# A change to a kernel

A Trainium2 kernel in raw Bass. Each change is traced through the code before it is run; then its result is given, and at the end why.

## The inputs

From the reference program:

~~~python
kernel_name = 'mk_prb_d1_jaxref_r8_17d34e'
~~~

The reference program's inputs, by name, type and shape:

~~~text
L0_attn_hidden_states: float32 [1, 1024, 256]
L0_attn_Wq: float32 [256, 256]
L0_attn_Wk: float32 [256, 256]
L0_attn_Wv: float32 [256, 256]
L0_attn_Wo: float32 [256, 256]
L0_attn_splat_positions: float32 [16, 8, 16]
L0_attn_splat_directions: float32 [16, 8, 16]
L0_attn_splat_log_scales: float32 [16, 8]
L0_attn_splat_log_amplitudes: float32 [16, 8]
L0_attn_directional_strength: float32 []
L0_attn_position_sensitivity: float32 []
L0_attn_gsa_strength: float32 []
L0_ffn_input_ids: int32 [4, 128]
L0_ffn_gate_w: float32 [16, 256]
L0_ffn_gate_b: float32 [16]
L0_ffn_W1: float32 [16, 176, 256]
L0_ffn_W3: float32 [16, 176, 256]
L0_ffn_W2: float32 [16, 256, 176]
L0_ffn_Ws1: float32 [176, 256]
L0_ffn_Ws3: float32 [176, 256]
L0_ffn_Ws2: float32 [256, 176]
~~~

## The kernel

This version passes the check below. Parts that the changes do not touch are left out, as marked.

~~~python
from contextlib import ExitStack
import concourse.bass as bass
from concourse import mybir
def bass_splat_attention_moe_layer(nc, x, wqkvo, positions, directions, log_scales, log_amplitudes,
                                   strength, sensitivity, gsa_gate, gate_w, gate_b,
                                   w13, w2, ws13, ws2, out):
    f32, bf16, u32 = mybir.dt.float32, mybir.dt.bfloat16, mybir.dt.uint32
    ALU, ACT, AX = mybir.AluOpType, mybir.ActivationFunctionType, mybir.AxisListType
    T, D = x.shape
    P = 128
    NT = T // P
    KD = D // P
    H, NS, HD = 16, 8, 16
    E, I, CAP = 16, 176, 128
    I2 = I // 2
    CH = 512
    NC = T // CH
    TC = CH // P
    GH = 2
# ... lines 20 to 26 stand in the diff
    KS = KR + 2
    NEG = -1.0e30
    DUMP = E * CAP
    EPS = 1e-5
    SAFE = 40.0
    xn_d = nc.dram_tensor("xn_scratch", (T, D), f32).ap()
    ids_d = nc.dram_tensor("ids_scratch", (DUMP + 2 * T, 1), u32).ap()
    ye_d = nc.dram_tensor("ye_scratch", (E * CAP, D), f32).ap()
    parts_d = [nc.dram_tensor(f"parts_scratch{n}", (H, SPL, HD, T), bf16).ap() for n in range(4)]
    gap_d = nc.dram_tensor("gap_scratch", (NG, 2, GH, T), bf16).ap()
    ctx = ExitStack()
    with ctx:
        def sb(name, shape, dt):
            return ctx.enter_context(nc.sbuf_tensor(name, shape, dt))
        def sem(name):
            return ctx.enter_context(nc.semaphore(name))
        acc = sb("acc", [P, NT, D], f32)
        xn = sb("xn", [P, NT, D], f32)
        xnT = sb("xnT", [P, KD, T], f32)
        wt = sb("wt", [P, 4, KD, D], f32)
        v_all = sb("v_all", [P, NT, D], f32)
        v_st = sb("v_st", [P, 2, NT, GH, 2 * HD], f32)
        stage = [sb(f"stage{n}", [KS, 2, GH, T], bf16) for n in range(4)]
        qs, ks, fq, fk = stage
# ... lines 51 to 57 left out
        feat = arena_o[:, :, :].rearrange("p (s m) t -> p s m t", s=2)
        probs = arena_p[:, :, :].rearrange("p (v s) (h n) -> p v s h n", v=2, h=GH)
        GW = GH * HD
        o_nat = arena_o[:, :, :].rearrange("p a t -> p (a t)")[:, 0:NT * (D + GW)].rearrange("p (n d) -> p n d", d=D + GW)
        oT = rest_
        gath = split[:, :, :, :, :].rearrange("p a b c t -> p (a b c t)").bitcast(f32)[:, 0:2 * NT * D] \
            .rearrange("p (k n d) -> p k n d", k=2, n=NT)
        w13_sb = sb("w13_sb", [P, EG, KD, 2 * I], f32)
        w2_sb = sb("w2_sb", [I2, EG, 2, D], f32)
        xe = sb("xe", [P, EG, D], f32)
        xeT = sb("xeT", [P, KD, P], f32)
        th = sb("th", [P, I], f32)
        h1 = sb("h1", [P, I], f32)
        hh = sb("hh", [P, I], f32)
# ... lines 72 to 77 stand in the diff
        mx = sb("mx", [P, 2, GH, TC, 2], f32)
        mneg = sb("mneg", [P, 2, GH, TC], f32)
        mhl = sb("mhl", [P, 2, 2, GH * TC], bf16)
        mT = sb("mT", [2 * GH * TC, 2, P], bf16)
        ident = sb("ident", [P, P], f32)
        ident_b = sb("ident_b", [P, P], bf16)
        mask_t = sb("mask_t", [P, P], bf16)
        mask_n = sb("mask_n", [P, P], bf16)
# ... lines 86 to 96 left out
        par = sb("par", [P, 26], f32)
# ... lines 98 to 102 left out
        own_hl = sb("own_hl", [P, 2, GH, NT], bf16)
        own_T = sb("own_T", [2 * GH * NT, P], bf16)
# ... lines 105 to 120 left out
        ids_cur = sb("ids_cur", [P, EG, 1], u32)
        ps = ctx.enter_context(nc.psum_tensor("ps", [P, 8, CH], f32))
        psb = ps[:, :, :].rearrange("p b n -> p (b n)").bitcast(bf16).rearrange("p (b n) -> p b n", b=8)
        par_in, wqk_in, wvo_in, gate_in, ws_in = (sem(n) for n in ("par_in", "wqk_in", "wvo_in", "gate_in", "ws_in"))
        consts = sem("consts")
        dve_step, pool_step = sem("dve_step"), sem("pool_step")
        x_in = [sem(f"x_in{n}") for n in range(NC)]
# ... lines 128 to 134 stand in the diff
        parts_out = [sem(f"parts_out{n}") for n in range(8)]
        qk_in = [sem(f"qk_in{n}") for n in range(2)]
        f_in = [sem(f"f_in{n}") for n in range(2)]
        aux_full, aux_free = sem("aux_full"), sem("aux_free")
        std_ready, std_exp, gsa_ready, gsa_exp = sem("std_ready"), sem("std_exp"), sem("gsa_ready"), sem("gsa_exp")
        acc_full, acc_free, acc_one = sem("acc_full"), sem("acc_free"), sem("acc_one")
        o_ready = sem("o_ready")
        shift_in = [sem(f"shift_in{n}") for n in range(NC)]
        v_ready, mhl_ready = sem("v_ready"), sem("mhl_ready")
        xe_in = [sem(f"xe_in{n}") for n in range(EG)]
        w_in = [sem(f"w_in{n}") for n in range(EG)]
        th_ready = sem("th_ready")
        ye_out = [sem(f"ye_out{n}") for n in range(EG)]
        gath_in = [sem(f"gath_in{n}") for n in range(NT)]
        y_out = sem("y_out")
        ident_ready, block_ready = sem("ident_ready"), sem("block_ready")
        second_rest, second_part = sem("second_rest"), sem("second_part")
        zeros_out, wide_ready = sem("zeros_out"), sem("wide_ready")
        own_in, own_plain, own_plain_read, own_full, own_read = (
            sem(n) for n in ("own_in", "own_plain", "own_plain_read", "own_full", "own_read"))
        own_step = sem("own_step")
        own_split, own_turned, own_rows, own_out = (sem(n) for n in ("own_split", "own_turned", "own_rows", "own_out"))
        block = ctx.enter_context(nc.Block())
        PRO = [("xnT", (k, tq)) for tq in range(NC) for k in range(KD)]
        PRO += [("proj", (0, 0, tc)) for tc in range(NC)] + [("gate", 0)]
        PRO += [("proj", (1, 0, tc)) for tc in range(NC)] + [("par", 0)]
        PRO += [("proj", (s, 1, tc)) for s in range(2) for tc in range(NC)]
# ... lines 162 to 175 stand in the diff
        max0 = [("max2", (h,)) for h in range(GH)] + [("max", (h, it, 0)) for h in range(GH) for it in range(2, TC)]
        max1 = [("max", (h, it, pc)) for h in range(GH) for it in range(TC, NT) for pc in range(2)]
        def spread(tasks, first, last):
            return [(first + (last + 1 - first) * n // len(tasks), t) for n, t in enumerate(tasks)]
        def slotted(*lists):
            slots = [[] for _ in range(NSLOT)]
            for entries in lists:
# ... lines 183 to 203 stand in the diff
        assert NPRE % AB == 0 and N1 % AB == 0
        before2, at = {}, NPRE + NH * N1
        for g in range(NH, NG):
            before2[g] = at
            at += len(banked(PLAN2[g]))
        before2[NG] = at
        def place(g, task, phase):
            if phase == 0:
                n = PRE.index(task)
                return 5 + n % AB, n + 1
            if phase == 1:
                n = banked(PLAN1).index(task)
                return 5 + n % AB, g * N1 + (NPRE + n + 1)
            n = before2[g] + (END if g == NG else banked(PLAN2[g])).index(task)
            return 5 + n % AB, n + 1
# ... lines 219 to 228 left out
        def _(pool):
            steps = [0]
            def link(ins):
                steps[0] += 1
                ins.then_inc(pool_step, 1)
                pool.wait_ge(pool_step, steps[0])
# ... lines 235 to 286 left out
            def values(g):
                src = v_all[:, :, bass.ds(g * (GH * HD), GH * HD)].rearrange("p n (h d) -> p n h d", h=GH)
                dst = v_st[:, bass.ds(g % 2, 1), :, :, 0:HD].rearrange("p o n h d -> p (o n) h d")
                nc.gpsimd.tensor_copy(dst, src).then_inc(v_ready, 1)
            def gather(g, f, first):
                if not first:
                    pool.wait_ge(aux_full, place(g - 1, ("xT", f), 1)[1])
                    pool.wait_ge(xe_in[f], 16 * g)
                nc.gpsimd.tensor_copy(ids_cur[:, f, :], ids_sb[:, bass.ds(g * EG + f, 1)]).then_inc(pool_ids, 1)
                pool.wait_ge(pool_ids, g * EG + (f + 1))
                pool.nop(nofuse=True)
                nc.gpsimd.indirect_dma_start(
                    out=xe[:, f, :], out_offset=None, in_=xn_d[:, :],
# ... lines 300 to 306 stand in the diff
                for f in range(EG):
                    gather(g, f, False)
                pool.wait_ge(acc_full, g * NC)
                values(g + 1)
            for f in range(EG):
                pool.wait_ge(ye_out[f], 16 * NH)
            for g in range(NH, NG - 1):
                for n in range({NH: NT}.get(g, 0)):
# ... lines 315 to 325 left out
        def _(sp):
            w_v = wqkvo.rearrange("w (k p) d -> p w k d", p=P)
            for n in range(NC):
                sp.dma_start(acc[:, n * TC:(n + 1) * TC, :],
                             x[n * CH:(n + 1) * CH, :].rearrange("(n p) d -> p n d", p=P)).then_inc(x_in[n], 16)
            for w in range(2):
# ... lines 332 to 337 stand in the diff
                n, m = SPLIT_ORDER[at]
                sp.wait_ge(parts_ready, at + 1)
                for s in range(SPL):
                    slot = s if n % 2 == 0 else SPL - 1 - s
                    if n < 2:
                        dst = parts_d[n][m * NS:(m + 1) * NS, slot, :, :]
                    else:
                        dst = parts_d[n][:, slot, m * NS:(m + 1) * NS, :]
                    sp.dma_start(dst, split[:, n, s, m, :]).then_inc(parts_out[at], 16)
# ... lines 347 to 354 left out
            def load_f(g, pr):
                load_rows(g, pr, 2, f_in[pr])
                load_rows(g, pr, 3, f_in[pr])
                sp.dma_start(fq[KR:KS, pr, :, :], gap_d[bass.ds(g, 1), :, :, :].rearrange("o s h t -> (o s) h t")).then_inc(f_in[pr], 16)
            def shift_rows(g, ic, pr, phase):
                sp.wait_ge(aux_free, place(g, ("shift", ic), phase)[1])
                for hl in range(2):
                    for h in range(GH):
                        row = (hl * GH + h) * TC
                        sp.dma_start(qs[KR + hl:KR + hl + 1, pr, h, ic * CH:(ic + 1) * CH],
                                     mT[row:row + TC, ic, :]).then_inc(shift_in[ic], 16)
            parts_to_dram(0)
            parts_to_dram(1)
            for at in range(2):
# ... lines 369 to 377 stand in the diff
                parts_to_dram(at)
            for at in range(2, 8):
                sp.wait_ge(parts_out[at], 16 * SPL)
# ... lines 381 to 383 left out
            with sp.If(needed > 0):
                with sp.Fori(0, NG) as g:
# ... lines 386 to 389 left out
                    sp.wait_ge(own_rows, g + 1)
                    sp.nop(nofuse=True)
                    sp.dma_start(gap_d[bass.ds(g, 1), :, :, :].rearrange("o s h (i t) -> (o s h i) t", t=P),
                                 own_T[:, :]).then_inc(own_out, 16)
                    sp.wait_ge(own_out, (g + 1) * 16)
                    sp.nop(nofuse=True)
# ... lines 396 to 401 stand in the diff
            def expert_in(g, f):
                sp.dma_start(w13_sb[:, f, :, :], w13[bass.ds(g * EG + f, 1), :, :]
                             .rearrange("o (k p) i -> p (o k) i", p=P)).then_inc(w_in[f], 16)
                sp.dma_start(w2_sb[:, f, :, :], w2[bass.ds(g * EG + f, 1), :, :]
                             .rearrange("o (k p) d -> p (o k) d", p=I2)).then_inc(w_in[f], 16)
            def body(g, pr, phase):
                if phase == 1 or g < NG - 1:
                    sp.wait_ge(acc_full, g * NC)
                    load_qk(g + 1, 1 - pr)
                    load_f(g + 1, 1 - pr)
                if phase == 1:
                    for f in range(EG):
# ... lines 414 to 424 stand in the diff
                        shift_rows(g, ic, 1 - pr, phase)
            with sp.Fori(0, NH // 2 - 1) as it:
                body(it * 2, 0, 1)
                body(it * 2 + 1, 1, 1)
            body(NH - 2, 0, 1)
            body(NH - 1, 1, 1)
            for g in range(NH, NG):
                body(g, g % 2, 2)
            for g, n in ((NG - 1, 0), (NG - 1, 2), (NG, TC), (NG, TC + 2)):
                sp.wait_ge(aux_free, place(g, ("out", (n, 2 if n < TC else 1)), 2)[1])
                sp.dma_start(out[n * P:(n + 2) * P, :].rearrange("(n p) d -> p n d", p=P), acc[:, n:n + 2, :]).then_inc(y_out, 16)
            sp.wait_ge(y_out, 16 * 4)
        @block.scalar
        def _(act):
            A = nc.scalar.activation
# ... lines 440 to 449 left out
            def bank_ready(n):
                act.wait_ge(pro_full, n + 1)
                return ps[:, n % PB, :]
            def evacuate(n):
                kind, a = PRO[n]
                b = bank_ready(n)
                if kind == "xnT":
                    k, tq = a
                    A(xnT[:, k, tq * CH:(tq + 1) * CH], b, ACT.Copy).then_inc(pro_act, 1)
                elif kind == "proj":
                    s, m, tc = a
                    A(qkT[:, s, m, tc * CH:(tc + 1) * CH], b, ACT.Copy).then_inc(pro_act, 1)
                elif kind == "feat":
# ... lines 463 to 470 stand in the diff
                if n < 2:
                    act.wait_ge(pro_act, reads[PRO.index(("proj", (n, m, 1)))][1])
                else:
                    act.wait_ge(features, n - 1)
                A(split[:, n, 0, m, :], src, ACT.Copy, scale=factor(n, m)).then_inc(first_part, 1)
            def part1(at):
                n, m = SPLIT_ORDER[at]
                act.wait_ge(second_rest, at + 1)
                A(split[:, n, 1, m, :], rest_[:, at % 2, :], ACT.Copy).then_inc(second_part, 1)
            def square(s, m):
                act.wait_ge(pro_act, reads[PRO.index(("proj", (s, m, 1)))][1])
                A(sq[s][:, m, :], qkT[:, s, m, :], ACT.Square).then_inc(squares, 1)
            tasks = [n for n, (k, _) in enumerate(PRO) if READER[k] == "act"]
# ... lines 484 to 512 left out
            for n in tasks[12:16]:
                evacuate(n)
            part1(2)
            part1(3)
            for n in tasks[16:20]:
# ... lines 518 to 531 stand in the diff
                    for turn in range(4):
                        var, s = divmod(turn, 2)
                        ready, done = (std_ready, std_exp) if var == 0 else (gsa_ready, gsa_exp)
                        off, _ = shape_of(ic, jb + s)
                        act.wait_ge(ready, g * (2 * NP) + (2 * p + s + 1))
                        A(probs[:, var, s, :, off:CH], ps[:, 1 + 2 * s:3 + 2 * s, off:CH], ACT.Exp).then_inc(done, 1)
                        for t in plan[4 * p + turn]:
                            if t[0] == "gu":
                                bank, count = place(g, t, phase)
                                act.wait_ge(aux_full, count)
                                A(th[:, :], ps[:, bank, 0:I], ACT.Tanh, scale=0.5).then_inc(th_ready, 1)
            with act.Fori(0, NH) as g:
                body(g, PLAN1, 1)
            for g in range(NH, NG):
                body(g, PLAN2[g], 2)
        @block.tensor
        def _(pe):
            M = nc.tensor.matmul
            pe.wait_ge(ident_ready, 1)
# ... lines 551 to 561 stand in the diff
                    for i in range(TC):
                        t = tq * TC + i
                        pe.wait_ge(xn_ready, t + 1)
                        last = nc.tensor.transpose(b[:, i * P:(i + 1) * P], xn[:, t, k * P:(k + 1) * P], ident[:, :])
                elif kind == "par":
                    pe.wait_ge(gw_ready, 1)
                    for w in range(3):
                        nc.tensor.transpose(b[:, w * P:(w + 1) * P], gwide[:, w, :], ident[:, :])
                    last = nc.tensor.transpose(b[0:1, 3 * P:4 * P], BND, ident[:, :])
                elif kind == "gate":
                    pe.wait_ge(gate_in, 32)
                    pe.wait_ge(pro_act, KD * NC)
                    for t in range(NT):
                        for k in range(KD):
                            last = M(b[:, t * E:(t + 1) * E], xnT[:, k, t * P:(t + 1) * P], gw_sb[:, k, :],
                                     start=k == 0, stop=k == KD - 1)
                elif kind == "proj":
# ... lines 579 to 581 left out
                    for k in range(KD):
                        last = M(b, wt[:, s, k, m * P:(m + 1) * P], xnT[:, k, tc * CH:(tc + 1) * CH],
                                 start=k == 0, stop=k == KD - 1)
                elif kind == "feat":
# ... lines 586 to 588 left out
                    for m in range(KD):
                        half = slice(64 * m, 64 * m + 64)
                        cols = slice(tc * CH, (tc + 1) * CH)
                        if w == 0:
                            M(b[half, :], gT[:, 0, half], sq[s][:, m, cols], start=True, stop=False)
                            last = M(b[half, :], gT[:, 1, half], qkT[:, s, m, cols], start=False, stop=True)
                        else:
                            last = M(b[half, :], gT[:, 2, half], qkT[:, s, m, cols], start=True, stop=True)
                elif kind == "cum":
                    pe.wait_ge(ohs_ready, 1)
                    pe.wait_ge(consts, 1)
                    M(b[:, 0:NT * E], upper[:, :], ohs[:, :, :].rearrange("p n e -> p (n e)"), start=True, stop=False)
                    for t in range(NT - 1):
# ... lines 602 to 607 stand in the diff
                        for k in range(KD):
# ... lines 609 to 614 stand in the diff
                    return
                bank, count = place(g, t, phase)
                b = ps[:, bank, :]
                if not isinstance(count, int) or count > AB:
                    pe.wait_ge(aux_free, count - AB)
                if kind == "max2":
                    for it in range(2):
                        n0, n1 = it * P, it * 2 * P + P
                        M(b[:, n0:n1], qs[0:KR, pr, a[0], it * P:(it + 1) * P], ks[0:KR, pr, a[0], 0:(it + 1) * P],
                          start=True, stop=False)
                        ins = M(b[:, n1 - P:n1], ident_b[:, :], mask_n[:, :], start=False, stop=True)
                elif kind == "max":
                    h, it, pc = a
                    n0, n1 = pc * CH, min((it + 1) * P, (pc + 1) * CH)
                    diag = n1 == (it + 1) * P
                    lhs = qs[0:KR, pr, h, it * P:(it + 1) * P]
                    ins = M(b[:, 0:n1 - n0], lhs, ks[0:KR, pr, h, n0:n1], start=True, stop=not diag)
                    if diag:
                        ins = M(b[:, n1 - n0 - P:n1 - n0], ident_b[:, :], mask_n[:, :], start=False, stop=True)
                elif kind == "shift":
                    pe.wait_ge(mhl_ready, (g + 1) * NC + (a + 1))
                    ins = nc.tensor.transpose(psb[0:2 * GH * TC, bank, 0:P],
                                              mhl[:, a, :, :].rearrange("p s c -> p (s c)"), ident_b[:, :])
                elif kind == "xT":
                    pe.wait_ge(xe_in[a], (g + 1) * 16)
# ... lines 640 to 654 stand in the diff
                        ins = nc.tensor.transpose(b[0:I2, c * P:(c + 1) * P], hh[:, c * I2:(c + 1) * I2], ident[:, :])
# ... lines 656 to 662 stand in the diff
                        ins = nc.tensor.transpose(b[:, i * P:(i + 1) * P], pv_sb[:, i * P:(i + 1) * P], ident[:, :])
                elif kind == "rows":
                    k, tq = a
                    pe.wait_ge(o_ready, NH * NC + 1 if k == 0 else NG * NC + tq)
                    for i in range(TC):
                        ins = nc.tensor.transpose(b[:, i * P:(i + 1) * P], o_nat[:, tq * TC + i, GW + k * P:GW + (k + 1) * P], ident[:, :])
                else:
                    n, k = a
                    for rows in (("rows", (0, 0)), ("rows", (0, 1))) if k == 0 else (("rows", (1, 0 if n < TC else 1)),):
                        at = NH if k == 0 else NG - 1 if n < TC else NG
                        pe.wait_ge(aux_free, place(at, rows, 2)[1])
                    if k:
                        pe.wait_ge(aux_free, place(NH, ("rows", (0, 1)), 2)[1])
                    ks_ = (0, 1) if k == 2 else (k,)
                    for i in range(2):
                        for kk in ks_:
                            ins = M(b[:, i * D:(i + 1) * D], oT[:, kk, (n + i) * P:(n + i + 1) * P], wt[:, 3, kk, :],
# ... lines 680 to 687 stand in the diff
                with pe.Fori(0, NG) as g:
                    pe.wait_ge(own_in, (g + 1) * (16 * 12))
                    for n in range(GH * NT):
                        h, it = divmod(n, NT)
                        cols = [(pc, pc * CH, min((it + 1) * P, (pc + 1) * CH)) for pc in range(it // TC + 1)]
# ... lines 693 to 714 stand in the diff
                if s == 0 and jb == 0:
                    pe.wait_ge(shift_in[ic], (g + 1) * 64)
                before = g * (2 * NP) + (2 * (p - 1) + s + 1)
                if not isinstance(before, int) or before > 0:
                    pe.wait_ge(gsa_exp, before)
                for h in range(GH):
                    b = ps[:, 1 + 2 * s + h, :]
                    ins = M(b[:, off:CH], ks[:, pr, h, (jb + s) * P:(jb + s + 1) * P],
                            qs[:, pr, h, ic * CH + off:(ic + 1) * CH], start=True, stop=not diag)
                    if diag:
                        ins = M(b[:, off:off + P], ident_b[:, :], mask_t[:, :], start=False, stop=True)
                ins.then_inc(std_ready, 1)
            def splat(g, pr, p, s):
                ic, jb = PAIRS[p]
                off, _ = shape_of(ic, jb + s)
                pe.wait_ge(std_exp, g * (2 * NP) + (2 * p + s + 1))
                for h in range(GH):
                    ins = M(ps[:, 1 + 2 * s + h, off:CH], fk[:, pr, h, (jb + s) * P:(jb + s + 1) * P],
# ... lines 733 to 735 left out
            def pv(g, pr, p, s):
                ic, jb = PAIRS[p]
                off, _ = shape_of(ic, jb + s)
# ... lines 739 to 743 left out
                for var in range(2):
                    for h in range(GH):
                        c = 2 * HD * (var * GH + h)
                        ins = M(ps[c:c + 2 * HD, 0, off:CH], v_st[:, pr, jb + s, h, :],
# ... lines 748 to 750 left out
            def body(g, pr, plan, phase, half):
                nxt = half + pr
                last = phase == 2 and g == NG - 1
# ... lines 754 to 759 left out
                for p in range(NP):
# ... lines 761 to 765 left out
                    for s in range(2):
                        pv(g, pr, p, s)
                        if p + 1 < NP:
                            std(g, pr, p + 1, s)
                        elif not last:
                            if s == 0:
                                pe.wait_ge(qk_in[1 - pr], (nxt + 1) * 96)
# ... lines 773 to 778 stand in the diff
                body(it * 2, 0, PLAN1, 1, it)
                body(it * 2 + 1, 1, PLAN1, 1, it)
            for g in range(NH, NG):
                body(g, g % 2, PLAN2[g], 2, g // 2)
            for t in END:
                aux(NG, t, 2, 0)
        @block.vector
        def _(dve):
            V = nc.vector
            steps, base = [0], [0]
            def link(ins):
                steps[0] += 1
                ins.then_inc(dve_step, 1)
                dve.wait_ge(dve_step, base[0] + steps[0])
            def tt(out, a, b, op):
                return V.tensor_tensor(out, a, b, op)
# ... lines 795 to 881 left out
            V.tensor_copy(gT[:, :, :].rearrange("p w c -> p (w c)"), ps[:, PRO.index(("par", 0)) % PB, 0:3 * P]).then_inc(pro_dve, 1)
# ... lines 883 to 901 left out
            def slots():
# ... lines 903 to 905 left out
                dve.wait_ge(pro_dve, 3)
                link(tt(G[8], G[7], iota_s[:, :, :], ALU.add))
                for k in range(2):
# ... lines 909 to 913 left out
                    tt(R[9], R[2 + k], R[5], ALU.mult)
                    tt(R[10], R[7], R[8], ALU.mult)
                    link(tt(R[11], R[7], dump[:, k, :], ALU.subtract))
                    tt(pairw[:, k, :], R[9], R[8], ALU.mult)
                    V.tensor_copy(gidx[:, k, :], R[10])
# ... lines 919 to 924 stand in the diff
            for s in range(2):
                dve.wait_ge(pro_act, reads[PRO.index(("feat", (s, 1, 1)))][1])
                gs, dr = feat[:, s, 0, :], feat[:, s, 1, :]
                if s == 0:
# ... lines 929 to 934 stand in the diff
                third_of(5 + 2 * s)
            dve.wait_ge(wide_ready, 1)
            needed = dve.value_load(wide[0:1, 0:1], min_val=0, max_val=1)
            with dve.If(needed > 0):
                V.memset(own_mx[:, :, :, :], 0.0).then_inc(own_read, 1)
# ... lines 940 to 946 stand in the diff
                        dve.wait_ge(own_plain, g * (GH * NT) + (n + 1))
                        V.reduce_max(own_mx[:, 0, h, it:it + 1], both[:, 0:(it + 1) * P], AX.X).then_inc(own_plain_read, 1)
                        dve.wait_ge(own_full, g * (GH * NT) + (n + 1))
                        V.reduce_max(own_mx[:, 1, h, it:it + 1], both[:, 0:(it + 1) * P], AX.X).then_inc(own_read, 1)
                    dve.wait_ge(own_plain_read, g * (GH * NT) + GH * NT)
                    dve.wait_ge(own_read, g * (GH * NT) + (GH * NT + 1))
                    tt(own_mx[:, 2, :, :], own_mx[:, 0, :, :], own_mx[:, 1, :, :], ALU.subtract).then_inc(own_step, 1)
                    dve.wait_ge(own_step, g * 2 + 1)
                    V.tensor_copy(own_hl[:, 0, :, :], own_mx[:, 2, :, :]).then_inc(own_step, 1)
# ... lines 956 to 962 stand in the diff
                kind, a = t
                if kind == "add":
                    k, n = a
                    dve.wait_ge(gath_in[n], 32)
                    link(V.scalar_tensor_tensor(out=acc[:, n, :], in0=gath[:, k, n, :], scalar=pairw[:, k, n:n + 1],
                                                in1=acc[:, n, :], op0=ALU.mult, op1=ALU.add))
                    return
                bank, count = place(g, t, phase)
                b = ps[:, bank, :]
                dve.wait_ge(aux_full, count)
                if kind == "max2":
                    V.reduce_max(mx[:, 0, a[0], 0, 0:1], b[:, 0:P], AX.X)
                    V.reduce_max(mx[:, 0, a[0], 1, 0:1], b[:, P:3 * P], AX.X).then_inc(aux_free, 1)
                elif kind == "max":
                    h, it, pc = a
                    n0, n1 = pc * CH, min((it + 1) * P, (pc + 1) * CH)
                    V.reduce_max(mx[:, it // TC, h, it % TC, pc:pc + 1], b[:, 0:n1 - n0], AX.X).then_inc(aux_free, 1)
                    if t == max0[-1] or t == max1[-1]:
# ... lines 981 to 989 left out
                        tt(mhl[:, ic, 1, :], m32, mhl[:, ic, 0, :], ALU.subtract).then_inc(mhl_ready, 1)
                elif kind == "shift":
                    if phase:
                        dve.wait_ge(shift_in[a], (g + 1) * 64)
                    V.tensor_copy(mT[:, a, :], psb[0:2 * GH * TC, bank, 0:P]).then_inc(aux_free, 1)
# ... lines 995 to 1015 stand in the diff
                    link(tt(recw[:, :, :], rec[:, :, :], blendw[:, :].unsqueeze(1).to_broadcast((P, TC, 4)), ALU.mult))
                    tt(onv[:, :, :, :], o4[:, :, :, 0:HD], recw[:, :, :].unsqueeze(3).to_broadcast((P, TC, 4, HD)), ALU.mult).then_inc(aux_free, 1)
                    dve.wait_ge(aux_free, count)
                    col = g * GW if a == 1 else g * GW + GW
                    dst = o_nat[:, a * TC:(a + 1) * TC, bass.ds(col, GW)].rearrange("p n (h d) -> p n h d", h=GH)
                    tt(dst, onv[:, :, 0:2, :], onv[:, :, 2:4, :], ALU.add).then_inc(o_ready, 1)
                elif kind == "rows":
                    k, tq = a
                    V.tensor_copy(oT[:, k, tq * CH:(tq + 1) * CH], b).then_inc(aux_free, 1)
                else:
                    n, k = a
                    dst = acc[:, n:n + 2, :].rearrange("p n d -> p (n d)")
                    tt(dst, b, dst, ALU.add).then_inc(aux_free, 1)
                    dve.wait_ge(aux_free, count)
# ... lines 1030 to 1037 stand in the diff
                for n in range(NSLOT):
                    if n == 0:
                        evac(g, 1)
                    if n == 8:
                        evac(g, 0)
                    for t in plan[n]:
                        aux(g, t, phase)
# ... lines 1045 to 1098 left out
~~~

## The check

Each version is built for the chip and then run in the instruction-level simulator with its race detector on. The run must end, and the outputs must be finite and agree with the reference within bounds. A version can fail by a data race, a semaphore race, a deadlock, NaN or inf, wrong values, a read of memory that it has not written, or a refusal by the build. The simulator fills memory that was never written with NaN and refuses most reads of bytes that still belong to an earlier tile.

## Change 1, to the kernel above

~~~diff
--- before.py
+++ after.py
@@ -20,7 +20,6 @@
     NG = H // GH
     NH = NG // 2
     EG = E // NH
-    SG = NT // NH
     SPL = 3
     RUNS = [(0, 0, 3, 0), (3, 0, 2, 1), (5, 0, 1, 2)]
     KR = HD * 6
@@ -72,6 +71,9 @@
         hT = sb("hT", [I2, 2, P], f32)
         ye = sb("ye", [P, EG, D], f32)
         pv_sb = sb("pv_sb", [P, CH], f32)
+        ye_flat = ye[:, :, :].rearrange("p f d -> p (f d)")
+        sth, shh = [ye_flat[:, 2 * I * n:2 * I * (n + 1)].rearrange("p (s i) -> p s i", s=2) for n in range(2)]
+        shT = pv_sb[0:I2, :].rearrange("p (s c t) -> p s c t", s=2, c=2)
         rec = sb("rec", [P, TC, 4], f32)
         recw = sb("recw", [P, TC, 4], f32)
         onv = sb("onv", [P, TC, 4, HD], f32)
@@ -128,7 +130,7 @@
         pool_ids = sem("pool_ids")
         norm_ready, norm_root, var_ready, var_root = sem("norm_ready"), sem("norm_root"), sem("var_ready"), sem("var_root")
         xn_ready, par_exp, gw_ready, gate_dve, gate_act = (sem(n) for n in ("xn_ready", "par_exp", "gw_ready", "gate_dve", "gate_act"))
-        ohs_ready, slots_ready, v_done = sem("ohs_ready"), sem("slots_ready"), sem("v_done")
+        ohs_ready, slots_ready, pro_th = sem("ohs_ready"), sem("slots_ready"), sem("pro_th")
         first_part, squares, features, parts_ready = sem("first_part"), sem("squares"), sem("features"), sem("parts_ready")
         pro_full = sem("pro_full")
         xn_out, ids0_out, ids_out, ids_in = sem("xn_out"), sem("ids0_out"), sem("ids_out"), sem("ids_in")
@@ -162,14 +164,26 @@
         PRO += [("feat", (0, tc, w)) for tc in range(NC) for w in range(2)]
         PRO += [("cum", 0)]
         PRO += [("feat", (1, tc, w)) for tc in range(NC) for w in range(2)]
-        PRO += [("v", n) for n in range(NT // 2)]
-        READER = {"xnT": "act", "par": "dve", "gate": "dve", "proj": "act", "feat": "act", "cum": "dve", "v": "act"}
+        PRO += [("sgu", 0), ("sgu", 1)] + [("v", n) for n in range(NT // 2)]
+        HEAD = len(PRO)
+        for u in range(NT // 2):
+            PRO += [("sgu", 2 * u + 2)] if 2 * u + 2 < NT else []
+            PRO += [("shT", u)]
+            PRO += [("sgu", 2 * u + 3)] if 2 * u + 3 < NT else []
+            PRO += [("sy", u)]
+        READER = {"xnT": "act", "par": "dve", "gate": "dve", "proj": "act", "feat": "act", "cum": "dve", "v": "act",
+                  "sgu": "dve", "shT": "act", "sy": "dve"}
         PB = 5
         pro_act, pro_dve = sem("pro_act"), sem("pro_dve")
         reads = []
         for n, (kind, _) in enumerate(PRO):
             who = READER[kind]
             reads.append((pro_act if who == "act" else pro_dve, 1 + sum(READER[k] == who for k, _ in PRO[:n])))
+        V_READ = reads[PRO.index(("v", NT // 2 - 1))][1]
+        ACT_READ = sum(READER[k] == "act" for k, _ in PRO)
+        DVE_READ = len(PRO) - ACT_READ
+        def full(*task):
+            return PRO.index(task) + 1
         PAIRS = [(ic, 2 * p) for ic in range(NC) for p in range((ic + 1) * TC // 2)]
         NP = len(PAIRS)
         NSLOT = 4 * NP
@@ -183,21 +197,24 @@
                 for at, t in entries:
                     slots[at].append(t)
             return slots
-        EXPERT, SHARED = ("xT", "gu", "hT", "y"), ("gu", "hT", "y")
+        EXPERT = ("xT", "gu", "hT", "y")
         own = [(1, ("oT", 1)), (9, ("oT", 0))]
         maxima = spread(max0, 4, 9) + [(11, ("shift", 0))] + spread(max1, 10, 21) + [(23, ("shift", 1))]
         PLAN1 = slotted(spread([(k, f) for f in range(EG) for k in EXPERT], 0, 22), own, maxima)
-        shared = spread([(k, f) for f in range(SG) for k in SHARED], 2, 20)
         PLAN2 = {
-            NH: slotted(own, maxima, shared, [(10, ("rows", (0, 0))), (14, ("rows", (0, 1)))]),
-            NH + 1: slotted(own, maxima, shared, spread([("add", (k, n)) for n in range(TC) for k in range(2)], 3, 22)),
-            NH + 2: slotted(own, maxima, shared, spread([("add", (k, n)) for n in range(TC, NT) for k in range(2)], 3, 22)),
-            NH + 3: slotted(own, shared, [(6, ("out", (TC, 0))), (10, ("out", (TC + 2, 0))), (12, ("rows", (1, 0))),
+            NH: slotted(own, maxima, [(10, ("rows", (0, 0))), (14, ("rows", (0, 1)))]),
+            NH + 1: slotted(own, maxima, spread([("add", (k, n)) for n in range(TC) for k in range(2)], 3, 22)),
+            NH + 2: slotted(own, maxima, spread([("add", (k, n)) for n in range(TC, NT) for k in range(2)], 3, 22)),
+            NH + 3: slotted(own, [(6, ("out", (TC, 0))), (10, ("out", (TC + 2, 0))), (12, ("rows", (1, 0))),
                                           (15, ("out", (0, 2))), (18, ("out", (2, 2)))]),
         }
         END = [("oT", 1), ("rows", (1, 1)), ("out", (TC, 1)), ("out", (TC + 2, 1))]
         PRE = max0 + [("shift", 0)] + max1 + [("shift", 1)]
         AB = 3
+        TAIL = []
+        for n, t in enumerate(PRE):
+            TAIL += [("pre", t)] + [("pro", m) for m in range(HEAD, len(PRO))
+                                    if (m - HEAD) * len(PRE) // (len(PRO) - HEAD) == n]
         def banked(plan):
             return [t for slot in plan for t in slot if t[0] != "add"]
         NPRE, N1 = len(PRE), len(banked(PLAN1))
@@ -300,7 +317,7 @@
                     in_offset=bass.IndirectOffsetOnAxis(ap=ids_cur[:, f, :], axis=0)).then_inc(xe_in[f], 16)
             for f in range(EG):
                 gather(0, f, True)
-            pool.wait_ge(v_done, NT // 2)
+            pool.wait_ge(pro_act, V_READ)
             values(0)
             values(1)
             with pool.Fori(1, NH) as g:
@@ -332,6 +349,8 @@
                 sp.dma_start(wt[:, w, :, :], w_v[:, w, :, :]).then_inc(wqk_in, 16)
             for w in range(2, 4):
                 sp.dma_start(wt[:, w, :, :], w_v[:, w, :, :]).then_inc(wvo_in, 16)
+            sp.dma_start(w13_sb[:, EG - 1, :, :], ws13.rearrange("(k p) i -> p k i", p=P)).then_inc(ws_in, 16)
+            sp.dma_start(w2_sb[:, EG - 1, :, :], ws2.rearrange("(k p) d -> p k d", p=I2)).then_inc(ws_in, 16)
             sp.wait_ge(xn_ready, NT)
             sp.dma_start(xn_d.rearrange("(n p) d -> p n d", p=P), xn[:, :, :]).then_inc(xn_out, 16)
             def parts_to_dram(at):
@@ -369,9 +388,11 @@
                 sp.wait_ge(parts_out[at], 16 * SPL)
             sp.wait_ge(consts, 1)
             load_qk(0, 0)
-            for f in range(EG):
+            def first_weights(f):
                 sp.dma_start(w13_sb[:, f, :, :], w13[f, :, :].rearrange("(k p) i -> p k i", p=P)).then_inc(w_in[f], 16)
                 sp.dma_start(w2_sb[:, f, :, :], w2[f, :, :].rearrange("(k p) d -> p k d", p=I2)).then_inc(w_in[f], 16)
+            for f in range(EG - 1):
+                first_weights(f)
             sp.dma_start(gap_d.rearrange("g s h t -> s g (h t)"),
                          fq[KR:KS, 0:1, :, :].rearrange("s o h t -> s o (h t)").to_broadcast((2, NG, GH * T))).then_inc(zeros_out, 16)
             for at in range(2, 8):
@@ -396,6 +417,8 @@
             load_f(0, 0)
             for ic in range(NC):
                 shift_rows(-1, ic, 0, 0)
+            sp.wait_ge(pro_full, len(PRO))
+            first_weights(EG - 1)
             def expert_out(g, f):
                 sp.wait_ge(aux_free, place(g, ("y", f), 1)[1])
                 sp.dma_start(ye_d[bass.ds((g * EG + f) * CAP, CAP), :], ye[:, f, :]).then_inc(ye_out[f], 16)
@@ -414,11 +437,7 @@
                         if f == EG // 2:
                             shift_rows(g, 0, 1 - pr, phase)
                         expert_out(g, f)
-                        if isinstance(g, int) and g == NH - 1:
-                            if f == 0:
-                                sp.dma_start(w13_sb[:, 0, :, :], ws13.rearrange("(k p) i -> p k i", p=P)).then_inc(ws_in, 16)
-                                sp.dma_start(w2_sb[:, 0, :, :], ws2.rearrange("(k p) d -> p k d", p=I2)).then_inc(ws_in, 16)
-                        else:
+                        if not isinstance(g, int) or g < NH - 1:
                             expert_in(g + 1, f)
                 if phase == 1 or g < NG - 1:
                     for ic in range(1 if phase == 1 else 0, NC):
@@ -463,8 +482,16 @@
                     s, tc, w = a
                     A(feat[:, s, w, tc * CH:(tc + 1) * CH], b, ACT.Exp if w == 0 else ACT.Tanh,
                       bias=BG if w == 0 else BD).then_inc(pro_act, 1)
-                else:
-                    A(v_all[:, 2 * a:2 * a + 2, :].rearrange("p n d -> p (n d)"), b, ACT.Copy).then_inc(v_done, 1)
+                elif kind == "v":
+                    A(v_all[:, 2 * a:2 * a + 2, :].rearrange("p n d -> p (n d)"), b, ACT.Copy).then_inc(pro_act, 1)
+                elif kind == "shT":
+                    if a:
+                        act.wait_ge(pro_full, full("sy", a - 1))
+                    A(pv_sb[0:I2, :], b[0:I2, :], ACT.Copy).then_inc(pro_act, 1)
+                elif kind == "sgu":
+                    if a >= 2:
+                        act.wait_ge(pro_dve, reads[PRO.index(("sgu", a - 2))][1])
+                    A(sth[:, a % 2, :], b[:, 0:I], ACT.Tanh, scale=0.5).then_inc(pro_th, 1)
             def part0(at):
                 n, m = SPLIT_ORDER[at]
                 src = qkT[:, n, m, :] if n < 2 else feat[:, n - 2, m, :]
@@ -518,14 +545,21 @@
                 evacuate(n)
             part0(4)
             part0(5)
+            evacuate(PRO.index(("sgu", 0)))
+            evacuate(PRO.index(("sgu", 1)))
             part1(4)
             part1(5)
+            evacuate(tasks[20])
+            evacuate(tasks[21])
             part0(6)
             part0(7)
-            for n in tasks[20:]:
-                evacuate(n)
+            evacuate(tasks[22])
+            evacuate(tasks[23])
             part1(6)
             part1(7)
+            for kind, n in TAIL:
+                if kind == "pro" and PRO[n][0] != "sy":
+                    evacuate(n)
             act.wait_ge(parts_ready, 8)
             def body(g, plan, phase):
                 for p, (ic, jb) in enumerate(PAIRS):
@@ -551,11 +585,10 @@
             def take(n):
                 if n >= PB:
                     s, c = reads[n - PB]
-                    if PRO[n - PB][0] == "v":
-                        s = v_done
                     pe.wait_ge(s, c)
                 return ps[:, n % PB, :]
-            for n, (kind, a) in enumerate(PRO):
+            def pro(n):
+                kind, a = PRO[n]
                 b = take(n)
                 if kind == "xnT":
                     k, tq = a
@@ -602,6 +635,21 @@
                         rest = NT - 1 - t
                         last = M(b[:, (t + 1) * E:NT * E].rearrange("p (n e) -> p n e", e=E), ones_b[:, :],
                                  ohs[:, t:t + 1, :].to_broadcast((P, rest, E)), start=False, stop=t == NT - 2)
+                elif kind == "sgu":
+                    pe.wait_ge(ws_in, 32)
+                    for k in range(KD):
+                        last = M(b[:, 0:2 * I], xnT[:, k, a * P:(a + 1) * P], w13_sb[:, EG - 1, k, :], start=k == 0, stop=k == KD - 1)
+                elif kind == "shT":
+                    for i in range(2):
+                        pe.wait_ge(pro_dve, reads[PRO.index(("sgu", 2 * a + i))][1])
+                        for c in range(2):
+                            last = nc.tensor.transpose(b[0:I2, (2 * i + c) * P:(2 * i + c + 1) * P],
+                                                       shh[:, i, c * I2:(c + 1) * I2], ident[:, :])
+                elif kind == "sy":
+                    pe.wait_ge(pro_act, reads[PRO.index(("shT", a))][1])
+                    for i in range(2):
+                        for c in range(2):
+                            last = M(b[:, i * D:(i + 1) * D], shT[:, i, c, :], w2_sb[:, EG - 1, c, :], start=c == 0, stop=c == 1)
                 else:
                     pe.wait_ge(wvo_in, 32)
                     for i in range(2):
@@ -609,6 +657,8 @@
                             last = M(b[:, i * D:(i + 1) * D], xnT[:, k, (2 * a + i) * P:(2 * a + i + 1) * P],
                                      wt[:, 2, k, :], start=k == 0, stop=k == KD - 1)
                 last.then_inc(pro_full, 1)
+            for n in range(HEAD):
+                pro(n)
             def aux(g, t, phase, pr):
                 kind, a = t
                 if kind == "add":
@@ -640,15 +690,10 @@
                     for k in range(KD):
                         ins = nc.tensor.transpose(b[:, k * P:(k + 1) * P], xe[:, a, k * P:(k + 1) * P], ident[:, :])
                 elif kind == "gu":
-                    if phase == 1:
-                        pe.wait_ge(aux_free, place(g, ("xT", a), phase)[1])
-                        pe.wait_ge(w_in[a], (g + 1) * 32)
-                    else:
-                        pe.wait_ge(ws_in, 32)
-                    t0 = (g - NH) * SG + a if phase == 2 else 0
+                    pe.wait_ge(aux_free, place(g, ("xT", a), phase)[1])
+                    pe.wait_ge(w_in[a], (g + 1) * 32)
                     for k in range(KD):
-                        lhs = xeT[:, k, :] if phase == 1 else xnT[:, k, t0 * P:(t0 + 1) * P]
-                        ins = M(b[:, 0:2 * I], lhs, w13_sb[:, a if phase == 1 else 0, k, :], start=k == 0, stop=k == KD - 1)
+                        ins = M(b[:, 0:2 * I], xeT[:, k, :], w13_sb[:, a, k, :], start=k == 0, stop=k == KD - 1)
                 elif kind == "hT":
                     pe.wait_ge(aux_free, place(g, ("gu", a), phase)[1])
                     for c in range(2):
@@ -656,7 +701,7 @@
                 elif kind == "y":
                     pe.wait_ge(aux_free, place(g, ("hT", a), phase)[1])
                     for c in range(2):
-                        ins = M(b[:, 0:D], hT[:, c, :], w2_sb[:, a if phase == 1 else 0, c, :], start=c == 0, stop=c == 1)
+                        ins = M(b[:, 0:D], hT[:, c, :], w2_sb[:, a, c, :], start=c == 0, stop=c == 1)
                 elif kind == "oT":
                     pe.wait_ge(acc_free, g * NC + (2 if a == 1 else 3))
                     for i in range(TC):
@@ -680,8 +725,6 @@
                                     start=kk == ks_[0], stop=kk == ks_[-1])
                 ins.then_inc(aux_full, 1)
             pe.wait_ge(wide_ready, 1)
-            pe.wait_ge(pro_act, reads[len(PRO) - NT // 2 - 1][1])
-            pe.wait_ge(v_done, NT // 2)
             pe.wait_ge(consts, 1)
             needed = pe.value_load(wide[0:1, 0:1], min_val=0, max_val=1)
             with pe.If(needed > 0):
@@ -693,22 +736,26 @@
                         pe.wait_ge(own_read, g * (GH * NT) + (n + 1))
                         for pc, n0, n1 in cols:
                             diag = n1 == (it + 1) * P
-                            ins = M(ps[:, 1 + pc, 0:n1 - n0], qs[0:KR, 1, h, it * P:(it + 1) * P], ks[0:KR, 1, h, n0:n1],
+                            ins = M(ps[:, 5 + pc, 0:n1 - n0], qs[0:KR, 1, h, it * P:(it + 1) * P], ks[0:KR, 1, h, n0:n1],
                                     start=True, stop=not diag)
                             if diag:
-                                ins = M(ps[:, 1 + pc, n1 - n0 - P:n1 - n0], ident_b[:, :], mask_n[:, :], start=False, stop=True)
+                                ins = M(ps[:, 5 + pc, n1 - n0 - P:n1 - n0], ident_b[:, :], mask_n[:, :], start=False, stop=True)
                         ins.then_inc(own_plain, 1)
                         pe.wait_ge(own_plain_read, g * (GH * NT) + (n + 1))
                         for pc, n0, n1 in cols:
-                            ins = M(ps[:, 1 + pc, 0:n1 - n0], fq[0:KR, 1, h, it * P:(it + 1) * P], fk[0:KR, 1, h, n0:n1],
+                            ins = M(ps[:, 5 + pc, 0:n1 - n0], fq[0:KR, 1, h, it * P:(it + 1) * P], fk[0:KR, 1, h, n0:n1],
                                     start=False, stop=True, skip_group_check=True)
                         ins.then_inc(own_full, 1)
                     pe.wait_ge(own_split, g + 1)
-                    nc.tensor.transpose(psb[0:2 * GH * NT, 3, 0:P], own_hl[:, :, :, :].rearrange("p s h n -> p (s h n)"),
+                    nc.tensor.transpose(psb[0:2 * GH * NT, 7, 0:P], own_hl[:, :, :, :].rearrange("p s h n -> p (s h n)"),
                                         ident_b[:, :]).then_inc(own_turned, 1)
+                pe.wait_ge(own_rows, NG)
             pe.wait_ge(qk_in[0], 96)
-            for t in PRE:
-                aux(-1, t, 0, 0)
+            for kind, t in TAIL:
+                if kind == "pre":
+                    aux(-1, t, 0, 0)
+                else:
+                    pro(t)
             def std(g, pr, p, s):
                 ic, jb = PAIRS[p]
                 off, diag = shape_of(ic, jb + s)
@@ -773,6 +820,8 @@
                             std(g + 1, 1 - pr, 0, s)
                         if s == 0:
                             slot(4 * p + 3)
+            pe.wait_ge(pro_act, ACT_READ)
+            pe.wait_ge(pro_dve, DVE_READ)
             std(0, 0, 0, 0)
             std(0, 0, 0, 1)
             with pe.Fori(0, NH // 2) as it:
@@ -919,6 +968,22 @@
                     link(tt(R[12], R[11], R[8], ALU.mult))
                     link(tt(R[13], R[12], dump[:, k, :], ALU.add))
                     V.tensor_copy(sidx[:, k, :], R[13]).then_inc(slots_ready, 1)
+            def shared(n):
+                kind, a = PRO[n]
+                b = ps[:, n % PB, :]
+                dve.wait_ge(pro_full, n + 1)
+                if kind == "sgu":
+                    dve.wait_ge(pro_th, a + 1)
+                    if a >= 1:
+                        dve.wait_ge(pro_dve, reads[PRO.index(("sgu", a - 1))][1])
+                    if a >= 2:
+                        dve.wait_ge(pro_full, full("shT", a // 2 - 1))
+                    link(V.scalar_tensor_tensor(out=h1[:, :], in0=sth[:, a % 2, :], scalar=1.0, in1=b[:, 0:I], op0=ALU.add, op1=ALU.mult))
+                    V.scalar_tensor_tensor(out=shh[:, a % 2, :], in0=h1[:, :], scalar=0.5, in1=b[:, I:2 * I],
+                                           op0=ALU.mult, op1=ALU.mult).then_inc(pro_dve, 1)
+                else:
+                    dst = acc[:, 2 * a:2 * a + 2, :].rearrange("p n d -> p (n d)")
+                    tt(dst, b, dst, ALU.add).then_inc(pro_dve, 1)
             rest_of(2)
             rest_of(3)
             slots()
@@ -929,6 +994,9 @@
                     V.scalar_tensor_tensor(out=dr, in0=gs, scalar=C2, in1=dr, op0=ALU.mult, op1=ALU.mult).then_inc(features, 1)
                 else:
                     tt(dr, gs, dr, ALU.mult).then_inc(features, 1)
+                if s:
+                    shared(PRO.index(("sgu", 0)))
+                    shared(PRO.index(("sgu", 1)))
                 rest_of(4 + 2 * s)
                 rest_of(5 + 2 * s)
                 third_of(4 + 2 * s)
@@ -940,7 +1008,7 @@
                 dve.wait_ge(own_read, 1)
                 V.memset(own_hl[:, :, :, :], 0.0).then_inc(own_turned, 1)
                 dve.wait_ge(own_turned, 1)
-                both = ps[:, 1:3, :].rearrange("p b n -> p (b n)")
+                both = ps[:, 5:7, :].rearrange("p b n -> p (b n)")
                 with dve.Fori(0, NG) as g:
                     for n in range(GH * NT):
                         h, it = divmod(n, NT)
@@ -956,7 +1024,7 @@
                     dve.wait_ge(own_step, g * 2 + 2)
                     tt(own_hl[:, 1, :, :], own_mx[:, 2, :, :], own_hl[:, 0, :, :], ALU.subtract).then_inc(own_split, 1)
                     dve.wait_ge(own_turned, g + 2)
-                    V.tensor_copy(own_T[:, :], psb[0:2 * GH * NT, 3, 0:P]).then_inc(own_rows, 1)
+                    V.tensor_copy(own_T[:, :], psb[0:2 * GH * NT, 7, 0:P]).then_inc(own_rows, 1)
             V.memset(mx[:, :, :, :, :], 0.0).then_inc(acc_free, 1)
             dve.wait_ge(acc_free, 1)
             def aux(g, t, phase):
@@ -995,21 +1063,15 @@
                 elif kind == "xT":
                     V.tensor_copy(xeT[:, :, :].rearrange("p k c -> p (k c)"), b[:, 0:D]).then_inc(aux_free, 1)
                 elif kind == "gu":
-                    first = g * EG + (a + 1) if phase == 1 else NH * EG + (g - NH) * SG + a + 1
-                    dve.wait_ge(th_ready, first)
+                    dve.wait_ge(th_ready, g * EG + (a + 1))
                     link(V.scalar_tensor_tensor(out=h1[:, :], in0=th[:, :], scalar=1.0, in1=b[:, 0:I], op0=ALU.add, op1=ALU.mult))
                     V.scalar_tensor_tensor(out=hh[:, :], in0=h1[:, :], scalar=0.5, in1=b[:, I:2 * I],
                                            op0=ALU.mult, op1=ALU.mult).then_inc(aux_free, 1)
                 elif kind == "hT":
                     V.tensor_copy(hT[:, :, :].rearrange("p k c -> p (k c)"), b[0:I2, 0:2 * P]).then_inc(aux_free, 1)
                 elif kind == "y":
-                    if phase == 1:
-                        dve.wait_ge(ye_out[a], g * 16)
-                        V.tensor_copy(ye[:, a, :], b[:, 0:D]).then_inc(aux_free, 1)
-                    else:
-                        dst = acc[:, (g - NH) * SG + a, :]
-                        tt(dst, b[:, 0:D], dst, ALU.add).then_inc(aux_free, 1)
-                        dve.wait_ge(aux_free, count)
+                    dve.wait_ge(ye_out[a], g * 16)
+                    V.tensor_copy(ye[:, a, :], b[:, 0:D]).then_inc(aux_free, 1)
                 elif kind == "oT":
                     o4 = b[:, :].rearrange("p (n v c) -> p n v c", n=TC, v=4)
                     link(V.reciprocal(rec[:, :, :], o4[:, :, :, HD]))
@@ -1030,8 +1092,13 @@
             def evac(g, ic):
                 dve.wait_ge(acc_full, g * NC if ic == 1 else g * NC + 1)
                 V.tensor_copy(pv_sb[:, :], ps[:, 0, :]).then_inc(acc_free, 1)
-            for t in PRE:
-                aux(-1, t, 0)
+            for kind, t in TAIL:
+                if kind == "pre":
+                    aux(-1, t, 0)
+                elif PRO[t][0] != "shT":
+                    shared(t)
+            dve.wait_ge(pro_act, ACT_READ)
+            dve.wait_ge(pro_dve, DVE_READ)
             V.memset(ps[:, 0, :], 1.0).then_inc(acc_one, 1)
             dve.wait_ge(acc_one, 1)
             def body(g, plan, phase):
~~~

### Trace

1. The hunks in order.
- `SG` is removed.
- `sth`, `shh` become views of `ye`, and `shT` a view of `pv_sb`.
- Semaphore `v_done` is replaced by `pro_th`.
- `PRO` gains `sgu`, `shT`, `sy` tasks on banks 0-4; `HEAD`, `V_READ`, `ACT_READ`, `DVE_READ` and `full` appear.
- `PLAN2` loses the shared-expert tasks; `TAIL` interleaves `PRE` with the new `PRO` tasks.
- Pool waits on `pro_act`.
- SP loads `ws13`, `ws2` early into slot `EG - 1`; expert 3's first weights move after `pro_full`; the late shared load goes.
- ACT `evacuate` gains branches and its order changes.
- PE gets `pro(n)`, the new matmuls, a simpler `gu`/`y`, own-maximum banks 5-7 instead of 1-3, `own_rows`, and waits before `std`.
- DVE gets `shared(n)`, banks 5-7, a `TAIL` loop and two waits before the memset of bank 0.

2. Constants. The plan and the wait `pv` slots are consistent with T=1024, D=256: NT=8, KD=2, NC=2, TC=4, NG=8, NH=4, EG=4, I=176, I2=88. `PRO`: xnT 0-3, proj and gate and par 4-13, feat 14-17, cum 18, feat 19-22, sgu0 23, sgu1 24, v 25-28, so HEAD=29. Then sgu2 29, shT0 30, sgu3 31, sy0 32, sgu4 33, shT1 34, sgu5 35, sy1 36, sgu6 37, shT2 38, sgu7 39, sy2 40, shT3 41, sy3 42. The length is 43. ACT readers: 4+8+8+4+4=28. DVE readers: gate, par, cum, 8 sgu, 4 sy = 15 = 43-28. `V_READ` = 24. `tasks[20..23]` are v0-v3, and the shT tasks follow.

3. Views. `ye` holds 4*256=1024 fp32 per partition; `sth` takes 0:352 and `shh` 352:704, so they are disjoint and fit. `pv_sb[0:88, 512]` splits as 2*2*128=512. The shT transposes fill all four 128-column pieces of rows 0:88 before ACT copies `b[0:I2, :]`, so nothing unwritten is read. No tensor is added, and one semaphore replaces another.

4. Do the counts arrive in the order that `reads` assumes? DVE issues sgu0, sgu1 in the s=1 trip, then sgu2, sgu3, sy0, sgu4 and so on, the `PRO` order; counts 4,5,6,7,8. ACT issues feat (to 20), v (21-24), shT (25-28). The Trainium skill's PSUM page says ScalarE and VectorE queues are strict FIFO. Each semaphore has one incrementing engine here, so no foreign increment meets a wait.

5. One sgu trip. PE `pro(23)` waits `ws_in` 32, which takes both shared DMAs at 16 each. ACT waits `pro_full` 24 and writes `sth` slot 0, raising `pro_th` to 1. DVE does `dve.wait_ge(pro_th, a + 1)` before reading the same bank, so the two readers do not overlap. PE reuses the bank after `pro_dve`, which follows ACT's read. Is `sth` overwritten early? sgu2 waits for `reads[...("sgu", a - 2)]`=4. Is `h1`? DVE waits for the previous sgu's `pro_dve`, and `link` orders the write with its read. Is `shh`? sgu2 waits `full("shT", 0)`=31. All three reuses close.

6. Head deadlock. ACT runs feat to 20, `part0(4)`, `part0(5)`, sgu0, sgu1, `part1(4)`. sgu0 needs PE task 23, whose `take` needs `pro_dve` 3, met in `slots()`, which DVE runs before the s loop. sgu1's `take(24)` needs feat task 19, already evacuated. Neither Tanh waits for DVE, so `third_of(4)` gets its `second_part`. In s=1 DVE needs `pro_act` 20, then does the `features` increment and sgu0, sgu1. v0-v2 need feat banks 20-22; v3 (n=28) needs `reads[23]`, `pro_dve` 4, which DVE gives before `rest_of(6)`. ACT reaches `part0(6)` after v0, v1 only. No cycle shows.

7. `TAIL` deadlock. `PRE` is 6+1+16+1=24 tasks. Offsets 0..13 times 24//14 land after PRE entries 0,1,3,5,6,8,10,12,13,15,17,18,20,22, so every task is placed once and in order. The suspicious wait is DVE at sgu4, which needs shT1, issued by PE later. PE issues PRE6, sgu4, PRE7, PRE8, shT1; PRE8 has count 9 and needs `aux_free` 6, while DVE has already finished PRE6 (count 7). shT1 needs sgu2, sgu3 and bank owner 29, all earlier. For sgu6, PE passes PRE14 and PRE15; count 16 needs 13 and DVE has given 14. For sgu2, PRE1 has no wait. Odd sgu tasks wait for a shT already issued. ACT's shT0 stands behind sgu2's Tanh, which needs `pro_full` 30 and `pro_dve` 4, so sy0's `pro_act` 25 comes. The last pair, shT3 at 20 and sy3 at 22, needs sgu6, sgu7 and ACT's copy. It closes.

8. `pv_sb` reuse: shT1's ACT copy waits `full("sy", 0)`=33, so PE has finished reading the earlier rows. The first `evac` write comes after DVE's `pro_act` 28 and `pro_dve` 15; the latter follows sy3's matmul. The same pair covers `ye` before `y` writes it, because the shT3 count follows PE's last read of `shh`.

9. Own branch. Before it PE no longer waits for v or sgu1 readers; the banks are now 5-7, outside `PB = 5`. PE, `both`, the transpose and its `psb` copy all name the new banks. PRE's first three tasks take 5-7 without an `aux_free` wait; `pe.wait_ge(own_rows, NG)` covers them, since each `own_rows` follows DVE's reads of that trip. Within the loop, `own_read` and `own_split` still hold PE off.

10. Weights. Slot 3 of `w13_sb`/`w2_sb` is first the shared expert's. `sp.wait_ge(pro_full, len(PRO))` =43 precedes `first_weights(EG - 1)`, and matmuls complete in program order, so all reads are over. `w_in[3]` still gains 32 first and 32 per group; experts at g=3 reload nothing. SP's preceding `shift_rows(-1, ...)` waits need only TAIL's shifts, and TAIL waits for no later SP work: the `qk_in[0]` load is issued above. No cycle.

11. Main entry. PE's first `std` writes banks 1-4 after `pro_act` 28 and `pro_dve` 15; DVE's memset of bank 0 waits for the same. Pool's `pro_act` 24 covers all v copies.

12. Numbers. sy uses `start=c == 0`, once per half. The second half's start clears bits but not data, as the Trainium skill's PSUM page states, and the first half is already complete. `acc` rows 2a, 2a+1 each receive the shared result once, (tanh+1)*gate*0.5*up, as before. The later `add` and `out` come after DVE's `pro_dve` 15 wait.

13. Plans. `PLAN2` banked sizes are 28, 26, 26, 7; `before2[NH]`=24+4*42=192. `place` derives bank and count from the same lists for PE, DVE and SP, so removing tasks shifts all together. `th_ready` now counts only g*4+a+1, matching ACT's only remaining `gu` tasks. The `link` base for the Fori lies in left-out lines; the added links are static and precede that loop.

14. Weighing. No fault was found. The riskiest new access is DVE's overwrite of `shh` while PE may still transpose it; `dve.wait_ge(pro_full, full("shT", a // 2 - 1))` closes it, and step 7 shows that wait is met. Residual risk lies in the aliases and link bookkeeping of left-out lines. The forecast is a pass.

Verdict before the run: it passes the check (chance of passing: 84 in 100).

### Result

The version passed the check.

## Why change 1 passed

A near version failed with a data race:

~~~text
RaceCondition: Single-core race (core 0)
WRITE(h1) without proper synchronization with prior op READ(h1) which is DVE instruction #129, but this WRITE is only synchronized with DVE instructions through #128.
Prior Instruction I-3838 : DVE TensorScalarPtr wait:S[dve_step]>=48 out=[dt.float32@ye_set+352:[[1024, 128], [1, 176]]] in=[dt.float32@h1_set:[[176, 128], [1, 176]], 0.5, dt.float32@ps_set+1712:[[4096, 128], [1, 176]]] op0=AluOpType.mult reverse0=False op1=AluOpType.mult reverse1=False apply_transpose=False is_tensor_scalar_addr=False is_scalar_tensor_tensor=True is_tensor_tensor_scan=False negate_second_output=False  update:S[pro_dve]++1
[cut]
~~~

From that version to this one:

~~~diff
--- before.py
+++ after.py
@@ -975,4 +975,6 @@
                 if kind == "sgu":
                     dve.wait_ge(pro_th, a + 1)
+                    if a >= 1:
+                        dve.wait_ge(pro_dve, reads[PRO.index(("sgu", a - 1))][1])
                     if a >= 2:
                         dve.wait_ge(pro_full, full("shT", a // 2 - 1))
~~~

The easiest place to break was the single `h1` buffer in DVE's `shared(n)`. Each `sgu` writes `h1` through `link(...)`, then a second instruction reads it and increments `pro_dve`. The link wait covers only the write. The next `sgu` writes `h1` again, and the passing version holds it with `dve.wait_ge(pro_dve, reads[PRO.index(("sgu", a - 1))][1])`, which the previous read itself satisfies.

The near version differs only by lacking that wait and its `if a >= 1:`. Its message names READ(h1) by DVE instruction #129, and says the WRITE is ordered only through #128, likely the linked write. The output at `ye_set+352` is `shh` slot 0, and `ps_set+1712` is bank 3, column 176. That fits `sgu` 0 (task 23) or `sgu` 4 (task 33); likely `sgu` 0, with `sgu` 1 as writer, whose wait on `pro_th` does not follow that read. The cut message does not name the writer.

The deciding rule comes from the message: a later DVE write needs a wait or an explicit drain that covers an earlier DVE read of the same bytes. The Trainium skill's VectorE page says the drain does not make a same-engine read-after-write safe; it gives no such measurement for a write after a read. The near version on a chip: not run.

The trace in hindsight. The forecast was right. Step 5 decided it: "DVE waits for the previous sgu's `pro_dve`" is the very wait the near version lacks. Recounted: 43 tasks, 28 ACT and 15 DVE readers, `HEAD` 29, 24 `PRE` tasks and the 14 offsets, 28, 26, 26 and 7 banked tasks, start 192 all hold.

Step 14 named `shh` as riskiest; the near run showed `h1` failing. Steps 6 and 13 leaned partly on left-out lines: the bodies of `slots`, `rest_of` and `third_of`, and the `link` base. The pass settles those doubts for the simulator.

To carry over. When a change issues repeated DVE tasks through one scratch buffer, check that the next write stands behind a wait or an explicit drain that covers the last reader, since a `link` on the earlier write does not cover the read after it.
